# A change to a kernel

A Trainium2 kernel in Tile for eight cores. Each change is traced through the code before it is run; then its result is given, and at the end why.

## The inputs

From the reference program:

~~~python
kernel_name = 'mk_xattn_ffn_d1_seqx_r2_35db0b'
~~~

The reference program's inputs, by name, type and shape, before any split over the cores:

~~~text
x: bfloat16 [8, 1024, 512]
ctx_1024: bfloat16 [8, 64, 512]
L0_xattn_ln_l_w: bfloat16 [512]
L0_xattn_ln_l_b: bfloat16 [512]
L0_xattn_ln_c_w: bfloat16 [512]
L0_xattn_ln_c_b: bfloat16 [512]
L0_xattn_Wq: bfloat16 [512, 1024]
L0_xattn_Wkv: bfloat16 [512, 2048]
L0_xattn_Wo: bfloat16 [1024, 512]
L0_xattn_bo: bfloat16 [512]
L0_ffn_clip_x: bfloat16 [1]
L0_ffn_clip_down: bfloat16 [1]
L0_ffn_w_gate: bfloat16 [1408, 512]
L0_ffn_w_up: bfloat16 [1408, 512]
L0_ffn_w_down: bfloat16 [512, 1408]
~~~

## The kernel

This version passes the check below.

~~~python
from concourse import bass, mybir
from concourse.libnrt import (
    PhysicalAddress,
    get_dma_mask_from_physical,
    logical_to_physical_core_id,
)
F32 = mybir.dt.float32
BF16 = mybir.dt.bfloat16
I16 = mybir.dt.int16
ALU = mybir.AluOpType
ACT = mybir.ActivationFunctionType
AX = mybir.AxisListType
ENG = mybir.EngineType
P = 128
TOK = 1024
NT = TOK // P
DIM = 512
KD = DIM // P
H = 16
D = 64
S = 64
INNER = H * D
FF = 1408
NI = FF // P
EPS = 1e-5
QMAX = 127.0
GROUPS = [list(range(8))]
PW = 4 * KD * P
PD = NI * 64
O_SC = PW + PD
O_SD = O_SC + 8
PAY = O_SD + 2 * 64
def input_shard_spec():
    ax = ("core_a", "core_b", "hbm")
    return {
        "x": (ax, None, None),
        "ctx_1024": (ax, None, None),
        "L0_ffn_w_down": (ax, None),
    }
class Region:
    def __init__(self, pool, at):
        self.pool, self.at = pool, at
    def tile(self, shape, dtype, name):
        n = mybir.dt.size(dtype)
        for d in shape[1:]:
            n *= d
        off = self.at
        self.at += -(-n // 32) * 32
        return self.pool.tile(shape, dtype, name=name, offset=off)
def kernel(tc, ins, outs):
    nc = tc.nc
    out = outs[0]
    x_d = ins["x"][0]
    ctx_d = ins["ctx_1024"][0]
    PSUM = bass.MemoryType.PSUM
    pid_sp = nc.sync.partition_id()
    with (
        tc.tile_pool(name="const", bufs=1) as cp,
        tc.tile_pool(name="small", bufs=2) as sp,
        tc.tile_pool(name="big", bufs=1) as big_pool,
    ):
        lnv = cp.tile([16, P], BF16, name="lnv")
        for n, key in enumerate(("ln_c_w", "ln_c_b", "ln_l_w", "ln_l_b")):
            (nc.sync if n == 0 else nc.scalar).dma_start(
                lnv[4 * n:4 * n + 4, :], ins["L0_xattn_" + key][:].rearrange("(k p) -> k p", p=P)
            )
        clips = cp.tile([1, 2], BF16, name="clips")
        nc.scalar.dma_start(clips[:, 0:1], ins["L0_ffn_clip_x"][:].unsqueeze(0))
        nc.scalar.dma_start(clips[:, 1:2], ins["L0_ffn_clip_down"][:].unsqueeze(0))
        ident = cp.tile([P, P], BF16, name="ident")
        nc.gpsimd.memset(ident[:], 0.0)
        nc.gpsimd.affine_select(
            out=ident[:], in_=ident[:], compare_op=ALU.not_equal, fill=1.0, base=0,
            pattern=[[-1, P]], channel_multiplier=1,
        )
        ones_row = cp.tile([1, P], F32, name="ones_row")
        nc.gpsimd.memset(ones_row[:], 1.0)
        frac = cp.tile([1, P], BF16, name="frac")
        nc.gpsimd.memset(frac[:], 0.5)
        nhalf = cp.tile([P, NT], F32, name="nhalf")
        nc.gpsimd.memset(nhalf[:], -0.5)
        identf = cp.tile([P, P], F32, name="identf")
        ones64 = cp.tile([64, P], F32, name="ones64")
        x2 = cp.tile([P, NT, DIM], F32, name="x2")
        am = cp.tile([P, NT], F32, name="am")
        wall = cp.tile([P, 8, PAY], BF16, name="wall")
        sig = cp.tile([1, 2], F32, name="sig")
        sgr = cp.tile([1, 2, P], F32, name="sgr")
        gx = cp.tile([1, 8], F32, name="gx")
        gh = cp.tile([1, 8], F32, name="gh")
        dummy = cp.tile([1, 2], F32, name="dummy")
        big = big_pool
        pa = Region(big, 16 * 1024)
        with (
            tc.tile_pool(name="wk", bufs=2) as wk,
            tc.tile_pool(name="psA", bufs=2, space=PSUM) as ps,
        ):
            def ps_sc(shape, dtype):
                return ps.tile(shape, dtype, name="sc", tag="sc", bufs=4)
            def ps_et(shape, dtype):
                return ps.tile(shape, dtype, name="et", tag="et", bufs=2)
            def ps_av(shape, dtype):
                return ps.tile(shape, dtype, name="av", tag="av", bufs=2)
            ctx = pa.tile([S, DIM], BF16, name="ctx")
            nc.sync.dma_start(ctx[:], ctx_d)
            x = pa.tile([P, NT, DIM], BF16, name="x")
            xr = x_d.rearrange("(p t) d -> p t d", p=P)
            nc.sync.dma_start(x[:, 0:2, :], xr[:, 0:2, :])
            nc.sync.dma_start(x[:, 2:4, :], xr[:, 2:4, :])
            wkv_d = ins["L0_xattn_Wkv"][:, :].rearrange("(k p) n -> p k n", p=P)
            wq_d = ins["L0_xattn_Wq"][:, :].rearrange("(k p) n -> p k n", p=P)
            wq = big_pool.tile([P, KD, INNER], BF16, name="wq", offset=0)
            wk_s = big_pool.tile([P, KD, INNER], BF16, name="wk_s", offset=8 * 1024)
            nc.sync.dma_start(wk_s[:], wkv_d[:, :, 0:INNER])
            nc.sync.dma_start(wq[:], wq_d)
            nc.sync.dma_start(x[:, 4:8, :], xr[:, 4:8, :])
            w4 = pa.tile([P, 4, DIM], BF16, name="w4")
            t1 = 8 + pid_sp * 3 // 8
            for n, key in enumerate(("L0_ffn_w_gate", "L0_ffn_w_up")):
                wd = ins[key]
                nc.sync.dma_start(w4[:, 2 * n, :], wd[bass.ds(pid_sp * P, P), :])
                nc.sync.dma_start(w4[:, 2 * n + 1, :], wd[bass.ds(t1 * P, P), :])
            wdn = pa.tile([64, FF], BF16, name="wdn")
            nc.sync.dma_start(wdn[:], ins["L0_ffn_w_down"][:, :])
            wv_s = pa.tile([P, KD, INNER], BF16, name="wv_s")
            nc.sync.dma_start(wv_s[:], wkv_d[:, :, INNER:2 * INNER])
            bo = pa.tile([1, DIM], BF16, name="bo")
            nc.sync.dma_start(bo[:], ins["L0_xattn_bo"][:].unsqueeze(0))
            wo = pa.tile([P, 8, DIM], BF16, name="wo")
            nc.sync.dma_start(wo[:], ins["L0_xattn_Wo"][:, :].rearrange("(k p) n -> p k n", p=P))
            warm = pa.tile([P, DIM], BF16, name="warm")
            nc.vector.memset(warm[:], 0.0)
            def keep_warm(n, ps_=None):
                pw = (ps_ or ps_av)([P, DIM], F32)
                for _ in range(n):
                    nc.tensor.matmul(pw[:], warm[:, 0:P], warm[:], start=True, stop=True)
            kb = pa.tile([P, 8, P], BF16, name="kb")
            vb = pa.tile([P, 8, P], BF16, name="vb")
            nc.gpsimd.memset(kb[:], 0.0)
            nc.gpsimd.tensor_copy(identf[:], ident[:])
            nc.gpsimd.memset(ones64[:], 1.0)
            nc.gpsimd.memset(vb[:], 0.0)
            latT = pa.tile([P, KD, TOK], BF16, name="latT")
            lat = pa.tile([P, NT, DIM], BF16, name="lat")
            mv = pa.tile([P, NT, 2], F32, name="mv")
            rs = pa.tile([P, NT], F32, name="rs")
            lnp = pa.tile([P, 16], F32, name="lnp")
            ctxT = pa.tile([P, KD, S], BF16, name="ctxT")
            wqT = pa.tile([P, 8, DIM], BF16, name="wqT")
            a_s = pa.tile([P, KD, S * H], BF16, name="a_s")
            b_s = pa.tile([P, 8, DIM], BF16, name="b_s")
            pay = pa.tile([P, PAY], BF16, name="pay")
            payf = pay[:].bitcast(F32)
            es, scs, eTs = {}, {}, {}
            stats, pavs = {}, {}
            sq = pa.tile([P, DIM], BF16, name="sq")
            nm = pa.tile([P, NT], F32, name="nm")
            ss = pa.tile([P, NT], F32, name="ss")
            nmr = pa.tile([P, NT], F32, name="nmr")
            RD = DIM ** -0.5
            def lat_stats(t0, n):
                for t in range(t0, t0 + n):
                    st = sp.tile([P, 6], F32, name="st_x")
                    nc.vector.bn_stats(st[:], x[:, t, :])
                    nc.vector.bn_aggr(mv[:, t, :], st[:])
                sl = slice(t0, t0 + n)
                nc.vector.tensor_scalar(rs[:, sl], mv[:, sl, 1], 1.0 + EPS, EPS * EPS, ALU.mult, ALU.add)
                nc.gpsimd.tensor_tensor(rs[:, sl], rs[:, sl], nhalf[:, sl], ALU.pow)
            def lat_sums(t0, n):
                for t in range(t0, t0 + n):
                    nc.scalar.activation(sq[:], x[:, t, :], ACT.Copy, accum_out=mv[:, t, 0:1])
                sl = slice(t0, t0 + n)
                nc.gpsimd.tensor_scalar(nm[:, sl], mv[:, sl, 0], -RD / DIM, None, ALU.mult)
                nc.gpsimd.tensor_scalar(mv[:, sl, 0], mv[:, sl, 0], 1.0 / DIM, None, ALU.mult)
            def lat_squares(t0, n):
                for t in range(t0, t0 + n):
                    nc.scalar.activation(
                        sq[:], x[:, t, :], ACT.Square, scale=RD, bias=nm[:, t:t + 1], accum_out=mv[:, t, 1:2]
                    )
                sl = slice(t0, t0 + n)
                nc.gpsimd.tensor_scalar(rs[:, sl], mv[:, sl, 1], 1.0 + EPS, EPS * EPS, ALU.mult, ALU.add)
                nc.gpsimd.tensor_tensor(rs[:, sl], rs[:, sl], nhalf[:, sl], ALU.pow)
            def lat_norm(t0, n, engine=nc.vector):
                for t in range(t0, t0 + n):
                    engine.tensor_scalar(
                        lat[:, t, :], x[:, t, :], mv[:, t, 0:1], rs[:, t:t + 1], ALU.subtract, ALU.mult
                    )
            def lat_trans(t0, n):
                per = 1024 // (n * P)
                for k0 in range(0, KD, per):
                    pt = ps_et([P, per, n * P], BF16)
                    for kk in range(per):
                        for tt in range(n):
                            nc.tensor.transpose(
                                pt[:, kk, tt * P:(tt + 1) * P], lat[:, t0 + tt, (k0 + kk) * P:(k0 + kk + 1) * P],
                                ident[:],
                            )
                    for kk in range(per):
                        k = k0 + kk
                        nc.scalar.activation(
                            latT[:, k, t0 * P:(t0 + n) * P], pt[:, kk, :], ACT.Identity,
                            scale=lnp[:, 8 + k:9 + k], bias=lnp[:, 12 + k:13 + k],
                        )
            def kv_blocks(dst, wsrc, scl):
                pk = ps_sc([P, 8, S], F32)
                for m in range(8):
                    for k in range(KD):
                        nc.tensor.matmul(
                            pk[:, m, :], wsrc[:, k, m * P:(m + 1) * P], ctxT[:, k, :],
                            start=(k == 0), stop=(k == KD - 1),
                        )
                d4 = dst[:].rearrange("p m (s b) -> p m s b", b=2)
                if dst is vb:
                    nc.scalar.mul(d4[0:64, :, :, 0], pk[0:64], scl)
                else:
                    nc.vector.tensor_scalar(d4[0:64, :, :, 0], pk[0:64], scl, None, ALU.mult)
                nc.scalar.mul(d4[64:128, :, :, 1], pk[64:128], scl)
            def make_v():
                kv_blocks(vb, wv_s, 1.0)
            def make_b():
                for m in range(8):
                    pq = (ps_av if m % 2 == 0 else ps_et)([P, DIM], F32)
                    nc.tensor.matmul(pq[:], vb[:, m, :], wo[:, m, :], start=True, stop=(m > 0))
                    if m == 0:
                        nc.tensor.matmul(pq[:], frac[:], bo[:], start=False, stop=True)
                    nc.scalar.copy(b_s[:, m, :], pq[:])
            def scores(g):
                t0, n = groups[g]
                scs[g] = []
                es[g] = wk.tile([P, 1, S * H], BF16, name="e", bufs=6)
                for j in range(n):
                    t = t0 + j
                    hfs = [ps_sc([P, 512], F32) for _ in range(2)]
                    scs[g].append(hfs)
                    for k in range(KD):
                        for hf in range(2):
                            nc.tensor.matmul(
                                hfs[hf][:], latT[:, k, t * P:(t + 1) * P],
                                a_s[:, k, 512 * hf:512 * hf + 512],
                                start=(k == 0), stop=(k == KD - 1),
                            )
            def copy_scores(g):
                nc.scalar.copy(es[g][:, 0, 0:512], scs[g][0][0][:])
            def clip_scores(g):
                yield lambda: nc.vector.tensor_scalar(
                    es[g][:, 0, 512:1024], scs[g][0][1][:], 11.0, -11.0, ALU.min, ALU.max
                )
            def views(g):
                q = 8 * groups[g][1]
                ef = es[g][:, 0:groups[g][1], :].rearrange("p g c -> p (g c)")
                return q, ef, ef.rearrange("p (m s b) -> p m s b", m=q, b=2)
            def sub_max(g):
                q, ef, e4 = views(g)
                mx_t = wk.tile([P, 8, 32, 2], BF16, name="mx")
                mx = mx_t[:, 0:q]
                tt = nc.vector.tensor_tensor
                yield lambda: nc.vector.tensor_scalar(
                    ef[:, 0:512], ef[:, 0:512], 11.0, -11.0, ALU.min, ALU.max
                )
                yield lambda: tt(mx, e4[:, :, 0:32, :], e4[:, :, 32:64, :], ALU.max)
                for w in (16, 8, 4, 2, 1):
                    yield lambda: tt(mx[:, :, 0:w, :], mx[:, :, 0:w, :], mx[:, :, w:2 * w, :], ALU.max)
                yield lambda: tt(e4, e4, mx[:, :, 0:1, :].to_broadcast([P, q, S, 2]), ALU.subtract)
            def exponent(g):
                q, ef, e4 = views(g)
                nc.scalar.activation(ef, ef, ACT.Exp)
            def normalize(g):
                q, ef, e4 = views(g)
                tt = nc.vector.tensor_tensor
                sm_t = wk.tile([P, 8, 32, 2], BF16, name="sm")
                sm = sm_t[:, 0:q]
                sf_t = wk.tile([P, 8, 8, 2], F32, name="sf")
                sf = sf_t[:, 0:q]
                ri = wk.tile([P, 8, 1, 2], F32, name="ri")
                rib = wk.tile([P, 8, 1, 2], BF16, name="rib")
                yield lambda: tt(sm, e4[:, :, 0:32, :], e4[:, :, 32:64, :], ALU.add)
                yield lambda: tt(sm[:, :, 0:16, :], sm[:, :, 0:16, :], sm[:, :, 16:32, :], ALU.add)
                yield lambda: tt(sf, sm[:, :, 0:8, :], sm[:, :, 8:16, :], ALU.add)
                for w in (4, 2, 1):
                    yield lambda: tt(sf[:, :, 0:w, :], sf[:, :, 0:w, :], sf[:, :, w:2 * w, :], ALU.add)
                yield lambda: nc.vector.reciprocal(ri[:, 0:q], sf[:, :, 0:1, :])
                yield lambda: nc.vector.tensor_copy(rib[:, 0:q], ri[:, 0:q])
                yield lambda: tt(e4, e4, rib[:, 0:q].to_broadcast([P, q, S, 2]), ALU.mult)
            def in_turn(*lists):
                lists = list(lists)
                while lists:
                    for li in list(lists):
                        op = next(li, None)
                        if op is None:
                            lists.remove(li)
                        else:
                            op()
            def flip(g):
                e = es.pop(g)
                pet = ps_et([P, 8, P], BF16)
                for m in range(8):
                    nc.tensor.transpose(pet[:, m, :], e[:, 0, m * P:(m + 1) * P], ident[:])
                eT = wk.tile([P, 8, P], BF16, name="eT", bufs=3)
                if g < NT - 1:
                    nc.scalar.copy(eT[:], pet[:])
                else:
                    nc.scalar.copy(eT[:, 0:4, :], pet[:, 0:4, :])
                    nc.vector.tensor_copy(eT[:, 4:8, :], pet[:, 4:8, :])
                    keep_warm(6, ps_sc)
                eTs[g] = [eT]
            def attend(g):
                t0, n = groups[g]
                for j in range(n):
                    t = t0 + j
                    pav = ps_av([P, DIM], F32)
                    nc.tensor.matmul(pav[:], ident[:], x[:, t, :], start=True, stop=False)
                    for m in range(8):
                        nc.tensor.matmul(pav[:], eTs[g][j][:, m, :], b_s[:, m, :], start=False, stop=(m == 7))
                    pavs[t] = pav
            def copy_x2(t):
                c = slice(t, t + 1)
                if t in BN:
                    st = sp.tile([P, 6], F32, name="st_2")
                    nc.vector.bn_stats(st[:], pavs[t][:])
                    nc.vector.bn_aggr(mv[:, t, :], st[:])
                    nc.scalar.copy(x2[:, t, :], pavs[t][:])
                    nc.vector.tensor_scalar(ss[:, c], mv[:, t, 1:2], EPS, None, ALU.add)
                    nc.gpsimd.tensor_tensor(ss[:, c], ss[:, c], nhalf[:, c], ALU.pow)
                else:
                    nc.scalar.activation(x2[:, t, :], pavs.pop(t)[:], ACT.Identity, accum_out=nm[:, c])
                    nc.gpsimd.tensor_scalar(nm[:, c], nm[:, c], -RD / DIM, None, ALU.mult)
            def ln_stats(t):
                c = slice(t, t + 1)
                nc.scalar.activation(
                    sq[:], x2[:, t, :], ACT.Square, scale=RD, bias=nm[:, c], accum_out=ss[:, c]
                )
                nc.gpsimd.tensor_scalar(ss[:, c], ss[:, c], EPS, None, ALU.add)
                nc.gpsimd.tensor_tensor(ss[:, c], ss[:, c], nhalf[:, c], ALU.pow)
                nc.gpsimd.tensor_scalar(nmr[:, c], nm[:, c], 1.0 / RD, ss[:, c], ALU.mult, ALU.mult)
            def ln_norm(t):
                c = slice(t, t + 1)
                nc.gpsimd.tensor_scalar(xn[:, t, :], x2[:, t, :], ss[:, c], nmr[:, c], ALU.mult, ALU.add)
            def ln_max(t):
                nc.vector.tensor_reduce(
                    am[:, t:t + 1], xn[:, t, :], AX.X, ALU.max, apply_absolute_value=True
                )
            BN = (6, 7)
            groups = [(t, 1) for t in range(NT)]
            NG = len(groups)
            with tc.manual_schedule(engines={ENG.PE, ENG.Activation, ENG.DVE, ENG.Pool}):
                nc.scalar.activation(sig[:], clips[:], ACT.Sigmoid)
                nc.scalar.activation(dummy[:], ones_row[:, 0:2], ACT.Exp)
                keep_warm(9)
                st = sp.tile([S, 6], F32, name="st_c")
                nc.vector.bn_stats(st[:], ctx[:])
                mvc = sp.tile([S, 2], F32, name="mvc")
                nc.vector.bn_aggr(mvc[:], st[:])
                rc = sp.tile([S, 1], F32, name="rc")
                nc.vector.tensor_scalar(rc[:], mvc[:, 1:2], EPS, None, ALU.add)
                nc.gpsimd.tensor_tensor(rc[:], rc[:], nhalf[0:S, 0:1], ALU.pow)
                lat_stats(0, 2)
                pt = ps_et([P, 16], BF16)
                nc.tensor.transpose(pt[:], lnv[:], ident[0:16, 0:16])
                nc.vector.tensor_copy(lnp[:], pt[:])
                cn = pa.tile([S, DIM], BF16, name="cn")
                nc.vector.tensor_scalar(cn[:], ctx[:], mvc[:, 0:1], rc[:], ALU.subtract, ALU.mult)
                pt = ps_et([P, KD, S], BF16)
                for k in range(KD):
                    nc.tensor.transpose(pt[:, k, :], cn[:, k * P:(k + 1) * P], ident[0:S, 0:S])
                lat_norm(0, 2)
                for k in range(KD):
                    nc.vector.tensor_scalar(
                        ctxT[:, k, :], pt[:, k, :], lnp[:, k:k + 1], lnp[:, 4 + k:5 + k], ALU.mult, ALU.add
                    )
                lat_trans(0, 2)
                lat_stats(2, 2)
                keep_warm(3)
                kv_blocks(kb, wk_s, D ** -0.5)
                lat_norm(2, 2)
                keep_warm(4)
                for g in range(4):
                    pt = ps_et([P, 2, KD, P], BF16)
                    for mm in range(2):
                        for k in range(KD):
                            m = 2 * g + mm
                            nc.tensor.transpose(pt[:, mm, k, :], wq[:, k, m * P:(m + 1) * P], ident[:])
                    o = wqT[:, 2 * g:2 * g + 2, :].rearrange("p m c -> p (m c)")
                    i_ = pt[:].rearrange("p m k c -> p (m k c)")
                    if g % 2 == 0:
                        nc.vector.tensor_copy(o, i_)
                    else:
                        nc.scalar.copy(o, i_)
                for g in range(2):
                    for k in range(KD):
                        pq = ps_sc([P, 4, P], F32)
                        for mm in range(4):
                            m = 4 * g + mm
                            nc.tensor.matmul(
                                pq[:, mm, :], wqT[:, m, k * P:(k + 1) * P], kb[:, m, :], start=True, stop=True
                            )
                        o = a_s[:, k, 512 * g:512 * g + 512]
                        i_ = pq[:].rearrange("p a c -> p (a c)")
                        if k % 2 == 0:
                            nc.vector.tensor_copy(o, i_)
                        else:
                            nc.scalar.copy(o, i_)
                wam = pa.tile([P, 4], F32, name="wam")
                wsc = payf[:, O_SC // 2:O_SC // 2 + 4]
                winv = pa.tile([P, 4], F32, name="winv")
                wi = pa.tile([P, 4, DIM], I16, name="wi")
                dam = pa.tile([64, 1], F32, name="dam")
                dam2 = pa.tile([64, 2], F32, name="dam2")
                dsc = pa.tile([64, 1], F32, name="dsc")
                dinv = pa.tile([64, 1], F32, name="dinv")
                di = pa.tile([64, FF], I16, name="di")
                ddg = pa.tile([64, 64], F32, name="ddg")
                def weights_absmax():
                    for j in range(4):
                        yield lambda: nc.vector.tensor_reduce(
                            wam[:, j:j + 1], w4[:, j, :], AX.X, ALU.max, apply_absolute_value=True
                        )
                        if j % 2 == 1:
                            h_ = slice(j // 2 * (FF // 2), (j // 2 + 1) * (FF // 2))
                            yield lambda: nc.vector.tensor_reduce(
                                dam2[:, j // 2:j // 2 + 1], wdn[:, h_], AX.X, ALU.max, apply_absolute_value=True
                            )
                def weights_scale():
                    nc.vector.tensor_tensor(dam[:], dam2[:, 0:1], dam2[:, 1:2], ALU.max)
                    nc.vector.tensor_scalar(wsc, wam[:], 1.0 / QMAX, None, ALU.mult)
                    nc.vector.tensor_scalar(dsc[:], dam[:], 1.0 / QMAX, None, ALU.mult)
                    nc.vector.reciprocal(winv[:], wsc)
                    nc.vector.reciprocal(dinv[:], dsc[:])
                    nc.vector.tensor_scalar(ddg[:], identf[0:64, 0:64], dsc[:], None, ALU.mult)
                def weights_quant(j0, j1):
                    for j in range(j0, j1):
                        nc.gpsimd.tensor_scalar(wi[:, j, :], w4[:, j, :], winv[:, j:j + 1], None, ALU.mult)
                    if j0 == 0:
                        nc.scalar.mul(di[:], wdn[:], dinv[:])
                def weights_clip():
                    nc.vector.tensor_scalar(w4[:], wi[:], QMAX, -QMAX - 1.0, ALU.min, ALU.max)
                    nc.vector.tensor_scalar(wdn[:], di[:], QMAX, -QMAX - 1.0, ALU.min, ALU.max)
                def weights_flip(g):
                    if g < 2:
                        pt = ps_et([P, 2, KD, P], BF16)
                        for jj in range(2):
                            for k in range(KD):
                                nc.tensor.transpose(
                                    pt[:, jj, k, :], w4[:, 2 * g + jj, k * P:(k + 1) * P], ident[:]
                                )
                        return lambda: nc.scalar.copy(
                            pay[:, 2 * g * DIM:(2 * g + 2) * DIM], pt[:].rearrange("p j k c -> p (j k c)")
                        )
                    pt = ps_et([P, NI, 64], BF16)
                    for c in range(NI):
                        nc.tensor.transpose(pt[:, c, :], wdn[:, c * P:(c + 1) * P], ident[0:64, 0:64])
                    return lambda: nc.scalar.copy(pay[:, PW:PW + PD], pt[:].rearrange("p i c -> p (i c)"))
                def weights_scale_row():
                    pq = ps_av([P, 64], F32)
                    nc.tensor.matmul(pq[:], ones64[:], ddg[:], start=True, stop=True)
                    nc.scalar.copy(payf[:, O_SD // 2:O_SD // 2 + 64], pq[:])
                def weights_send():
                    with tc.collective(replica_groups=GROUPS, shared_outs=[wall[:]], sems=1) as cc:
                        (recv,) = cc.sems
                        inc = cc.remote_dma_broadcast_einops(
                            wall[:], pay[:], remote_sem=recv, repeat="R p f -> S p R f"
                        )
                        cc.wait_inc(recv, inc, acquire=[wall[:]])
                xn = big_pool.tile([P, NT, DIM], F32, name="xn", offset=0)
                am7 = pa.tile([P, 1], F32, name="am7")
                none = iter(())
                wmax = weights_absmax()
                on = lambda t: 0 <= t < NT
                lat_sums(4, 2)
                scores(0)
                copy_scores(0)
                in_turn(wmax)
                in_turn(clip_scores(0))
                weights_scale()
                lat_trans(2, 2)
                lat_squares(4, 2)
                scores(1)
                copy_scores(1)
                in_turn(sub_max(0))
                in_turn(clip_scores(1))
                lat_sums(6, 2)
                weights_quant(0, 2)
                scores(2)
                late = []
                for i in range(7):
                    in_turn(
                        normalize(i - 1) if on(i - 1) else none,
                        sub_max(i + 1) if on(i + 1) else none,
                        clip_scores(i + 2) if on(i + 2) else none,
                    )
                    exponent(i)
                    if i == 0:
                        lat_norm(4, 2)
                        lat_squares(6, 2)
                        weights_quant(2, 4)
                    if i == 1:
                        lat_norm(6, 2)
                    if i == 2:
                        weights_clip()
                    if 0 <= i - 2 <= 3:
                        flip(i - 2)
                    for f in late:
                        f()
                    late = []
                    if on(i + 2):
                        copy_scores(i + 2)
                    if on(i - 3):
                        copy_x2(i - 3)
                    if on(i - 4):
                        ln_stats(i - 4)
                    if on(i - 5):
                        ln_norm(i - 5)
                    if i == 0:
                        make_v()
                    if on(i + 3):
                        scores(i + 3)
                    if i == 0:
                        lat_trans(4, 2)
                    if i == 1:
                        make_b()
                        weights_scale_row()
                        lat_trans(6, 2)
                    if on(i - 2):
                        attend(i - 2)
                    if i in (2, 3, 4):
                        late.append(weights_flip(i - 2))
                    if i == 5:
                        weights_send()
                    if i >= 5:
                        flip(i - 1)
                exponent(7)
                in_turn(normalize(6), normalize(7))
                attend(5)
                copy_x2(4)
                ln_stats(3)
                ln_norm(2)
                flip(6)
                ln_stats(4)
                copy_x2(5)
                flip(7)
                attend(6)
                ln_max(0)
                for w_ in range(2):
                    nc.vector.tensor_scalar(
                        sgr[:, w_, :], ones_row[:], sig[:, w_:w_ + 1], 1.0 / QMAX, ALU.mult, ALU.mult
                    )
                ln_max(1)
                ln_max(2)
                ln_norm(3)
                ln_norm(4)
                ln_stats(5)
                attend(7)
                copy_x2(6)
                ln_norm(5)
                ln_max(3)
                nc.vector.tensor_scalar(
                    xn[:, 6, :], pavs[6][:], mv[:, 6, 0:1], ss[:, 6:7], ALU.subtract, ALU.mult
                )
                copy_x2(7)
                d7 = pa.tile([P, DIM], F32, name="d7")
                nc.vector.tensor_scalar(d7[:], pavs[7][:], mv[:, 7, 0:1], None, ALU.subtract)
                ln_max(6)
                nc.vector.tensor_reduce(am7[:], d7[:], AX.X, ALU.max, apply_absolute_value=True)
                ln_max(4)
                nc.vector.tensor_tensor(am[:, 7:8], am7[:], ss[:, 7:8], ALU.mult)
                ln_max(5)
                nc.scalar.mul(xn[:, 7, :], d7[:], ss[:, 7:8])
                nc.scalar.activation(dummy[:], ones_row[:, 0:2], ACT.Silu)
        def global_scale(vec, gbuf, which, pst):
            v1 = sp.tile([P, 1], F32, name="v1")
            nc.vector.tensor_reduce(v1[:], vec, AX.X, ALU.max)
            ptr = pst.tile([1, P], F32, name="ptr", tag="pt")
            nc.tensor.transpose(ptr[:], v1[:], identf[:])
            lm = cp.tile([1, 1], F32, name=f"lm{which}")
            nc.vector.tensor_reduce(lm[:], ptr[:], AX.X, ALU.max)
            with tc.collective(replica_groups=GROUPS, shared_outs=[gbuf[:]], sems=1) as cc:
                (recv,) = cc.sems
                inc = cc.remote_dma_broadcast_einops(gbuf[:], lm[:], remote_sem=recv, repeat="R p c -> S p (R c)")
                cc.wait_inc(recv, inc, acquire=[gbuf[:]])
            pb = pst.tile([P, 8], F32, name="pb", tag="pt")
            nc.tensor.matmul(pb[:], sgr[:, which, :], gbuf[:], start=True, stop=True)
            sb = cp.tile([P, 2], F32, name=f"sb{which}")
            nc.vector.tensor_reduce(sb[:, 0:1], pb[:], AX.X, ALU.max)
            nc.vector.reciprocal(sb[:, 1:2], sb[:, 0:1])
            return sb
        wallf = wall[:].rearrange("p r f -> p (r f)").bitcast(F32).rearrange("p (r f) -> p r f", r=8)
        recv_buf = None
        with (
            tc.tile_pool(name="wk2", bufs=2) as wk2,
            tc.tile_pool(name="ps_t2", bufs=2, space=PSUM) as ps_t2,
            tc.tile_pool(name="ps_g", bufs=3, space=PSUM) as ps_g,
        ):
            pb_ = Region(big_pool, 56 * 1024)
            sx = global_scale(am[:], gx, 0, ps_t2)
            xqT = big_pool.tile([P, KD, TOK], BF16, name="xqT", offset=16 * 1024)
            for t in range(NT):
                qi = wk2.tile([P, DIM], I16, name="qi")
                nc.vector.tensor_scalar(qi[:], xn[:, t, :], sx[:, 1:2], None, ALU.mult)
                qb = wk2.tile([P, DIM], BF16, name="qb")
                nc.vector.tensor_scalar(qb[:], qi[:], QMAX, -QMAX - 1.0, ALU.min, ALU.max)
                pt = ps_t2.tile([P, KD, P], BF16, name="pt", tag="pt")
                for k in range(KD):
                    nc.tensor.transpose(pt[:, k, :], qb[:, k * P:(k + 1) * P], ident[:])
                nc.scalar.copy(xqT[:, :, t * P:(t + 1) * P], pt[:])
            wsx = pb_.tile([P, 8, 4], F32, name="wsx")
            nc.vector.tensor_scalar(
                wsx[:], wallf[:, :, O_SC // 2:O_SC // 2 + 4], sx[:, 0:1], None, ALU.mult
            )
            def slot(i):
                return (i, 0) if i < 8 else (3 * (i - 8), 1)
            hb = pb_.tile([P, NI, TOK], BF16, name="hb")
            hm = pb_.tile([P, NI, 2], F32, name="hm")
            for hf in range(2):
                tok = slice(512 * hf, 512 * hf + 512)
                for i in range(NI):
                    r, e_ = slot(i)
                    pg = ps_g.tile([P, 512], F32, name="pg")
                    pu = ps_g.tile([P, 512], F32, name="pu")
                    for dst, base in ((pg, e_), (pu, 2 + e_)):
                        for k in range(KD):
                            o = base * DIM + k * P
                            nc.tensor.matmul(
                                dst[:], wall[:, r, o:o + P], xqT[:, k, tok], start=(k == 0), stop=(k == KD - 1)
                            )
                    sl = wk2.tile([P, 512], F32, name="sl")
                    nc.scalar.activation(sl[:], pg[:], ACT.Silu, scale=wsx[:, r, e_:e_ + 1])
                    nc.vector.scalar_tensor_tensor(
                        hb[:, i, tok], pu[:], wsx[:, r, 2 + e_:3 + e_], sl[:], ALU.mult, ALU.mult
                    )
                    nc.vector.tensor_reduce(
                        hm[:, i, hf:hf + 1], hb[:, i, tok], AX.X, ALU.max, apply_absolute_value=True
                    )
            sh = global_scale(hm[:].rearrange("p i h -> p (i h)"), gh, 1, ps_t2)
            sdh = pb_.tile([P, 8, 64], F32, name="sdh")
            ob = pb_.tile([P, NT, DIM], BF16, name="ob")
            hq = pb_.tile([P, NI, TOK], BF16, name="hq")
            outr = out.rearrange("b (p t) d -> p b t d", p=P)
            recv_buf = big_pool.tile([P, NT, 7, DIM], BF16, name="recv_buf", offset=0)
            his, pds = {}, {}
            def h_round(t, engine, i0, i1):
                if i0 == 0:
                    his[t] = wk2.tile([P, NI, P], I16, name="hi", bufs=3)
                o, i_ = his[t][:, i0:i1, :], hb[:, i0:i1, t * P:(t + 1) * P]
                if engine is nc.scalar:
                    nc.scalar.activation(o, i_, ACT.Copy, scale=sh[:, 1:2])
                else:
                    nc.vector.tensor_scalar(o, i_, sh[:, 1:2], None, ALU.mult)
            def h_clip(t, i0, i1):
                nc.vector.tensor_scalar(
                    hq[:, i0:i1, t * P:(t + 1) * P], his[t][:, i0:i1, :], QMAX, -QMAX - 1.0, ALU.min, ALU.max
                )
            def down(t):
                pds[t] = pd = ps_g.tile([P, DIM], F32, name="pd", tag="pg")
                for i in range(NI):
                    nc.tensor.matmul(
                        pd[:], hq[:, i, t * P:(t + 1) * P], wall[:, :, PW + i * 64:PW + (i + 1) * 64],
                        start=(i == 0), stop=(i == NI - 1),
                    )
            def finish_tile(t):
                tmp = wk2.tile([P, DIM], F32, name="tmp")
                nc.vector.tensor_tensor(tmp[:], pds.pop(t)[:], sdh[:].rearrange("p r c -> p (r c)"), ALU.mult)
                nc.vector.tensor_tensor(ob[:, t, :], tmp[:], x2[:, t, :], ALU.add)
            with tc.manual_schedule(engines={ENG.PE, ENG.Activation, ENG.DVE}):
                h_round(0, nc.scalar, 0, 5)
                h_round(0, nc.vector, 5, NI)
                h_clip(0, 0, 5)
                h_clip(0, 5, NI)
                nc.vector.tensor_scalar(
                    sdh[:], wallf[:, :, O_SD // 2:O_SD // 2 + 64], sh[:, 0:1], None, ALU.mult
                )
                h_round(1, nc.scalar, 0, NI)
                h_clip(1, 0, NI)
                h_round(2, nc.scalar, 0, NI)
                for t in range(NT):
                    down(t)
                    if t + 2 < NT:
                        h_clip(t + 2, 0, NI)
                    if t + 3 < NT:
                        h_round(t + 3, nc.scalar, 0, NI)
                    finish_tile(t)
                    nc.scalar.dma_start(outr[:, 0, t, :], ob[:, t, :])
            with tc.collective(replica_groups=GROUPS, shared_outs=[recv_buf[:]], sems=NT) as cc:
                for arm in tc.SwitchCoreId([ENG.Pool, ENG.SP], n=128):
                    rank = arm.logical % 8
                    base = arm.logical - rank
                    phys = [logical_to_physical_core_id(base + r, arm.node_id_4) for r in range(8)]
                    masks = [get_dma_mask_from_physical(int(arm) % 128 if r == rank else phys[r], phys[0]) for r in range(8)]
                    if rank == 0:
                        cc.wait_entry_barrier(synchronizes=[recv_buf[:]])
                        for t in range(NT):
                            n = sum(bin(masks[r]).count("1") for r in range(1, 8))
                            cc.wait_inc(cc.sems[t], n, acquire=[recv_buf[:, t, :, :]])
                            nc.sync.dma_start(outr[:, 1:8, t, :], recv_buf[:, t, :, :])
                    else:
                        pa0 = PhysicalAddress.from_phys(phys[0], node_id=arm.node_id_4)
                        for t in range(NT):
                            cc.remote_dma(
                                recv_buf[:, t, rank - 1, :], ob[:, t, :], remote_sem=cc.sems[t],
                                pid=pa0.pnc, routing_id=pa0.rid, dma_engine_mask=masks[rank],
                            )
~~~

## The check

Each version is built for the chip and then run in the instruction-level simulator with its race detector on. The run must end, and the outputs must be finite and agree with the reference within bounds. A version can fail by a data race, a semaphore race, a deadlock, NaN or inf, wrong values, a read of memory that it has not written, or a refusal by the build. The simulator fills memory that was never written with NaN and refuses most reads of bytes that still belong to an earlier tile. Tile gives a tile its slot at its first write; tiles of one tag take their slots in the order in which the code first writes them, while other ready work may be reordered; a deadlock over slots is found when the kernel is built.

## Change 1, to the kernel above

~~~diff
--- before.py
+++ after.py
@@ -1,3 +1,4 @@
+import itertools
 from concourse import bass, mybir
 from concourse.libnrt import (
     PhysicalAddress,
@@ -106,13 +107,16 @@
             x = pa.tile([P, NT, DIM], BF16, name="x")
             xr = x_d.rearrange("(p t) d -> p t d", p=P)
             nc.sync.dma_start(x[:, 0:2, :], xr[:, 0:2, :])
-            nc.sync.dma_start(x[:, 2:4, :], xr[:, 2:4, :])
             wkv_d = ins["L0_xattn_Wkv"][:, :].rearrange("(k p) n -> p k n", p=P)
             wq_d = ins["L0_xattn_Wq"][:, :].rearrange("(k p) n -> p k n", p=P)
             wq = big_pool.tile([P, KD, INNER], BF16, name="wq", offset=0)
             wk_s = big_pool.tile([P, KD, INNER], BF16, name="wk_s", offset=8 * 1024)
-            nc.sync.dma_start(wk_s[:], wkv_d[:, :, 0:INNER])
             nc.sync.dma_start(wq[:], wq_d)
+            for h_ in range(2):
+                nc.sync.dma_start(
+                    wk_s[:, :, 512 * h_:512 * h_ + 512], wkv_d[:, :, 512 * h_:512 * h_ + 512]
+                )
+            nc.sync.dma_start(x[:, 2:4, :], xr[:, 2:4, :])
             nc.sync.dma_start(x[:, 4:8, :], xr[:, 4:8, :])
             w4 = pa.tile([P, 4, DIM], BF16, name="w4")
             t1 = 8 + pid_sp * 3 // 8
@@ -201,24 +205,25 @@
                             latT[:, k, t0 * P:(t0 + n) * P], pt[:, kk, :], ACT.Identity,
                             scale=lnp[:, 8 + k:9 + k], bias=lnp[:, 12 + k:13 + k],
                         )
-            def kv_blocks(dst, wsrc, scl):
-                pk = ps_sc([P, 8, S], F32)
-                for m in range(8):
+            def kv_blocks(dst, wsrc, scl, m0, m1):
+                n = m1 - m0
+                pk = ps_sc([P, n, S], F32)
+                for m in range(m0, m1):
                     for k in range(KD):
                         nc.tensor.matmul(
-                            pk[:, m, :], wsrc[:, k, m * P:(m + 1) * P], ctxT[:, k, :],
+                            pk[:, m - m0, :], wsrc[:, k, m * P:(m + 1) * P], ctxT[:, k, :],
                             start=(k == 0), stop=(k == KD - 1),
                         )
-                d4 = dst[:].rearrange("p m (s b) -> p m s b", b=2)
+                d4 = dst[:, m0:m1, :].rearrange("p m (s b) -> p m s b", b=2)
                 if dst is vb:
                     nc.scalar.mul(d4[0:64, :, :, 0], pk[0:64], scl)
                 else:
                     nc.vector.tensor_scalar(d4[0:64, :, :, 0], pk[0:64], scl, None, ALU.mult)
                 nc.scalar.mul(d4[64:128, :, :, 1], pk[64:128], scl)
             def make_v():
-                kv_blocks(vb, wv_s, 1.0)
-            def make_b():
-                for m in range(8):
+                kv_blocks(vb, wv_s, 1.0, 0, 8)
+            def make_b(m0, m1):
+                for m in range(m0, m1):
                     pq = (ps_av if m % 2 == 0 else ps_et)([P, DIM], F32)
                     nc.tensor.matmul(pq[:], vb[:, m, :], wo[:, m, :], start=True, stop=(m > 0))
                     if m == 0:
@@ -367,13 +372,7 @@
                     nc.vector.tensor_scalar(
                         ctxT[:, k, :], pt[:, k, :], lnp[:, k:k + 1], lnp[:, 4 + k:5 + k], ALU.mult, ALU.add
                     )
-                lat_trans(0, 2)
-                lat_stats(2, 2)
-                keep_warm(3)
-                kv_blocks(kb, wk_s, D ** -0.5)
-                lat_norm(2, 2)
-                keep_warm(4)
-                for g in range(4):
+                def wq_trans(g):
                     pt = ps_et([P, 2, KD, P], BF16)
                     for mm in range(2):
                         for k in range(KD):
@@ -385,6 +384,15 @@
                         nc.vector.tensor_copy(o, i_)
                     else:
                         nc.scalar.copy(o, i_)
+                wq_trans(0)
+                wq_trans(1)
+                kv_blocks(kb, wk_s, D ** -0.5, 0, 4)
+                wq_trans(2)
+                wq_trans(3)
+                lat_trans(0, 2)
+                kv_blocks(kb, wk_s, D ** -0.5, 4, 8)
+                lat_stats(2, 2)
+                lat_norm(2, 2)
                 for g in range(2):
                     for k in range(KD):
                         pq = ps_sc([P, 4, P], F32)
@@ -409,30 +417,30 @@
                 dinv = pa.tile([64, 1], F32, name="dinv")
                 di = pa.tile([64, FF], I16, name="di")
                 ddg = pa.tile([64, 64], F32, name="ddg")
-                def weights_absmax():
-                    for j in range(4):
+                def gate_up_absmax(j0, j1):
+                    for j in range(j0, j1):
                         yield lambda: nc.vector.tensor_reduce(
                             wam[:, j:j + 1], w4[:, j, :], AX.X, ALU.max, apply_absolute_value=True
                         )
-                        if j % 2 == 1:
-                            h_ = slice(j // 2 * (FF // 2), (j // 2 + 1) * (FF // 2))
-                            yield lambda: nc.vector.tensor_reduce(
-                                dam2[:, j // 2:j // 2 + 1], wdn[:, h_], AX.X, ALU.max, apply_absolute_value=True
-                            )
-                def weights_scale():
+                def gate_up_scale():
+                    nc.vector.tensor_scalar(wsc, wam[:], 1.0 / QMAX, None, ALU.mult)
+                    nc.vector.reciprocal(winv[:], wsc)
+                    for j in range(4):
+                        nc.gpsimd.tensor_scalar(wi[:, j, :], w4[:, j, :], winv[:, j:j + 1], None, ALU.mult)
+                def gate_up_clip():
+                    nc.vector.tensor_scalar(w4[:], wi[:], QMAX, -QMAX - 1.0, ALU.min, ALU.max)
+                def down_absmax(j):
+                    h_ = slice(j * (FF // 2), (j + 1) * (FF // 2))
+                    nc.vector.tensor_reduce(
+                        dam2[:, j:j + 1], wdn[:, h_], AX.X, ALU.max, apply_absolute_value=True
+                    )
+                def down_scale():
                     nc.vector.tensor_tensor(dam[:], dam2[:, 0:1], dam2[:, 1:2], ALU.max)
-                    nc.vector.tensor_scalar(wsc, wam[:], 1.0 / QMAX, None, ALU.mult)
                     nc.vector.tensor_scalar(dsc[:], dam[:], 1.0 / QMAX, None, ALU.mult)
-                    nc.vector.reciprocal(winv[:], wsc)
                     nc.vector.reciprocal(dinv[:], dsc[:])
                     nc.vector.tensor_scalar(ddg[:], identf[0:64, 0:64], dsc[:], None, ALU.mult)
-                def weights_quant(j0, j1):
-                    for j in range(j0, j1):
-                        nc.gpsimd.tensor_scalar(wi[:, j, :], w4[:, j, :], winv[:, j:j + 1], None, ALU.mult)
-                    if j0 == 0:
-                        nc.scalar.mul(di[:], wdn[:], dinv[:])
-                def weights_clip():
-                    nc.vector.tensor_scalar(w4[:], wi[:], QMAX, -QMAX - 1.0, ALU.min, ALU.max)
+                    nc.scalar.mul(di[:], wdn[:], dinv[:])
+                def down_clip():
                     nc.vector.tensor_scalar(wdn[:], di[:], QMAX, -QMAX - 1.0, ALU.min, ALU.max)
                 def weights_flip(g):
                     if g < 2:
@@ -463,95 +471,98 @@
                 xn = big_pool.tile([P, NT, DIM], F32, name="xn", offset=0)
                 am7 = pa.tile([P, 1], F32, name="am7")
                 none = iter(())
-                wmax = weights_absmax()
                 on = lambda t: 0 <= t < NT
+                late = []
+                S_AT = {0: 3, 1: 4, 2: 5, 3: 6}
+                def step(i):
+                    if on(i - 1):
+                        flip(i - 1)
+                    for f in late:
+                        f()
+                    late.clear()
+                    if i == 5:
+                        scores(7)
+                    if on(i + 2):
+                        copy_scores(i + 2)
+                        in_turn(clip_scores(i + 2))
+                    if i == 0:
+                        lat_squares(6, 2)
+                    if i == 1:
+                        lat_norm(6, 2)
+                        down_absmax(0)
+                    if i == 2:
+                        gate_up_clip()
+                        down_absmax(1)
+                        down_scale()
+                    if i == 3:
+                        down_clip()
+                    if on(i - 5):
+                        ln_max(i - 5)
+                    m_ops = sub_max(i + 1) if on(i + 1) else none
+                    for _ in range(2):
+                        in_turn(itertools.islice(m_ops, 1))
+                    in_turn(normalize(i), m_ops)
+                    if i == 0:
+                        lat_norm(4, 2)
+                    if on(i - 2):
+                        copy_x2(i - 2)
+                    if on(i - 3):
+                        ln_stats(i - 3)
+                    if on(i - 4):
+                        ln_norm(i - 4)
+                    if i == 0:
+                        make_v()
+                    if i == 1:
+                        make_b(4, 8)
+                    if i in S_AT:
+                        scores(S_AT[i])
+                    if i in (0, 2):
+                        lat_trans(4 + i, 2)
+                    if i == 0:
+                        make_b(0, 4)
+                    if i in (3, 4):
+                        late.append(weights_flip(i - 3))
+                    if i == 4:
+                        late.append(weights_flip(2))
+                    if on(i - 1):
+                        attend(i - 1)
+                    if i == 4:
+                        weights_scale_row()
+                    if on(i + 1):
+                        exponent(i + 1)
                 lat_sums(4, 2)
                 scores(0)
                 copy_scores(0)
-                in_turn(wmax)
+                in_turn(gate_up_absmax(0, 3))
                 in_turn(clip_scores(0))
-                weights_scale()
                 lat_trans(2, 2)
-                lat_squares(4, 2)
                 scores(1)
                 copy_scores(1)
-                in_turn(sub_max(0))
+                in_turn(sub_max(0), gate_up_absmax(3, 4))
+                exponent(0)
+                gate_up_scale()
                 in_turn(clip_scores(1))
+                lat_squares(4, 2)
                 lat_sums(6, 2)
-                weights_quant(0, 2)
                 scores(2)
-                late = []
-                for i in range(7):
-                    in_turn(
-                        normalize(i - 1) if on(i - 1) else none,
-                        sub_max(i + 1) if on(i + 1) else none,
-                        clip_scores(i + 2) if on(i + 2) else none,
-                    )
-                    exponent(i)
-                    if i == 0:
-                        lat_norm(4, 2)
-                        lat_squares(6, 2)
-                        weights_quant(2, 4)
-                    if i == 1:
-                        lat_norm(6, 2)
-                    if i == 2:
-                        weights_clip()
-                    if 0 <= i - 2 <= 3:
-                        flip(i - 2)
-                    for f in late:
-                        f()
-                    late = []
-                    if on(i + 2):
-                        copy_scores(i + 2)
-                    if on(i - 3):
-                        copy_x2(i - 3)
-                    if on(i - 4):
-                        ln_stats(i - 4)
-                    if on(i - 5):
-                        ln_norm(i - 5)
-                    if i == 0:
-                        make_v()
-                    if on(i + 3):
-                        scores(i + 3)
-                    if i == 0:
-                        lat_trans(4, 2)
-                    if i == 1:
-                        make_b()
-                        weights_scale_row()
-                        lat_trans(6, 2)
-                    if on(i - 2):
-                        attend(i - 2)
-                    if i in (2, 3, 4):
-                        late.append(weights_flip(i - 2))
-                    if i == 5:
-                        weights_send()
-                    if i >= 5:
-                        flip(i - 1)
-                exponent(7)
-                in_turn(normalize(6), normalize(7))
-                attend(5)
-                copy_x2(4)
-                ln_stats(3)
-                ln_norm(2)
-                flip(6)
-                ln_stats(4)
-                copy_x2(5)
+                for i in range(5):
+                    step(i)
+            with tc.manual_schedule(engines={ENG.PE, ENG.Activation, ENG.DVE}):
+                step(5)
+                weights_send()
+                step(6)
+                step(7)
+                copy_x2(6)
+                ln_stats(5)
+                ln_norm(4)
                 flip(7)
-                attend(6)
-                ln_max(0)
+                ln_max(3)
                 for w_ in range(2):
                     nc.vector.tensor_scalar(
                         sgr[:, w_, :], ones_row[:], sig[:, w_:w_ + 1], 1.0 / QMAX, ALU.mult, ALU.mult
                     )
-                ln_max(1)
-                ln_max(2)
-                ln_norm(3)
-                ln_norm(4)
-                ln_stats(5)
                 attend(7)
-                copy_x2(6)
                 ln_norm(5)
-                ln_max(3)
                 nc.vector.tensor_scalar(
                     xn[:, 6, :], pavs[6][:], mv[:, 6, 0:1], ss[:, 6:7], ALU.subtract, ALU.mult
                 )
~~~

### Trace

1. Hunks, in order.
 - `import itertools` is added.
 - Loads: `x[:, 2:4, :]` moves after `wq` and `wk_s`; `wk_s` loads in two 512-column halves.
 - `kv_blocks` gains `m0, m1`, so its `pk` (tag sc) is `[P, n, S]`; `make_b` gains a range (tags av and et).
 - The wq transposes become `wq_trans(g)` (tag et), interleaved with two `kv_blocks` halves; two `keep_warm` calls go.
 - The weight helpers split into `gate_up_*` and `down_*` (`wam`, `wi`, `winv`, `dam2`, `di`, `w4`, `wdn`).
 - The main loop becomes `step(i)`, with its own order of flips, scores, copies and late weight copies. Steps 5 to 7 and the tail sit in a second `manual_schedule` without Pool.

2. Loads. Do the halves cover `wk_s`? `512 * h_:512 * h_ + 512` with h_=0 and 1 gives columns 0:512 and 512:1024, the whole INNER=1024. `x[:, 2:4, :]` is still written ahead of `lat_stats(2, 2)`. All of `x` is loaded by three copies: 0:2, 2:4 and 4:8. Nothing is missing.

3. `kv_blocks`. For m0=4, m1=8: n=4, `pk[:, m - m0, :]` runs 0..3, and `dst[:, 4:8, :]` takes the matching blocks. For `make_v`, n=8 gives 8·64·4 = 2048 bytes, one bank. Both `kb` halves precede the `a_s` matmuls that read `kb[:, m, :]` for m 0..7. `wq_trans(0..3)` fills `wqT` before the same matmuls. Shapes and order hold.

4. Are names and producers in place? `gate_up_absmax(0, 3)` writes `wam` columns 0..2, and `gate_up_absmax(3, 4)` column 3, before `gate_up_scale()` reads `wam[:]`. `down_absmax(0)` is in step 1, and `down_absmax(1)` and `down_scale()` in step 2, so `dam2` and `di` are complete before `down_clip()` in step 3. `gate_up_clip()` in step 2 precedes `weights_flip(0)` in step 3. `none` is an exhausted iterator, safe under `islice`. The removed helpers are called nowhere.

5. Does each score have its latent tiles? scores(3) in step 0 uses `lat_trans(2, 2)` from before the loop. scores(4) in step 1 uses `lat_trans(4, 2)` from step 0. scores(6) in step 3 uses `lat_trans(6, 2)` from step 2, whose `lat_norm(6, 2)` was in step 1. scores(7) comes in step 5, just before `copy_scores(7)`. Every producer is earlier in the code.

6. Tag sc, 4 slots. Here a slot deadlock needs a first write whose slot is released only by that same instruction or by one later in the code. Before `make_v` in step 0, scores(0) and (1) have been copied and clipped, and `copy_scores(2)` and its clip come earlier in step 0. Then `make_v` takes one slot and scores(3) two. In step 1, `copy_scores(3)` and clip precede scores(4). At most two score tiles are live at a new allocation, so sc is sound.

7. Tag av, 2 slots. `attend(i-1)` allocates one `pav` per step and `copy_x2(i-2)` has read the earlier one in that step. In step 4, attend(3) holds one and `weights_scale_row()` takes the other, copied at once. In step 5, `copy_x2(3)` precedes attend(4). The tail has pavs[6] and pavs[7] live together, which is two. It fits.

8. Tag et, 2 slots (`tag="et", bufs=2`). The transient users (`wq_trans`, `lat_trans`, `make_b` odd m, `flip`) have their evacuating copies issued within the same call. The exception is `weights_flip`, which writes `pt` by PE transposes and returns a lambda; the ACT copy that reads `pt` is issued only when the lambda runs. How many such tiles can be held when `flip` asks for a slot?
 - Step 3: `late.append(weights_flip(i - 3))` with i=3 holds one et tile.
 - Step 4: first `flip(3)` takes the second slot and its `nc.scalar.copy(eT[:], pet[:])` frees it; then `for f in late: f()` copies weights_flip(0). Both slots are free.
 - Still step 4: `if i in (3, 4)` issues weights_flip(1), and `if i == 4: late.append(weights_flip(2))` issues another. Now both slots are held, with two copies pending in `late`. attend(3), `weights_scale_row` and exponent(5) follow; none of them runs the lambdas.

9. Step 5 opens with `if on(i - 1): flip(i - 1)`, that is flip(4), ahead of `for f in late: f()`. flip(4) calls `ps_et([P, 8, P], BF16)`, and its first transpose on PE needs a third et slot. Both slots are released only after the lambda copies to `pay`, which are ACT instructions. On ACT, flip(4)'s `nc.scalar.copy(eT[:], pet[:])` (4 < NT - 1, so the ACT branch) stands before those lambda copies. ACT thus waits for PE's transposes of `pet`, PE waits for an et slot, and the slot waits for the ACT copies queued behind. That is a cycle.

10. Can something break it? The second `manual_schedule` still names `ENG.PE` and `ENG.Activation`, so both keep code order there, and the block boundary issues no lambda. Could the slots be larger in number? sc 4 + et 2 + av 2 fill the 8 PSUM banks which the Trainium skill's PSUM page gives per partition, and `bufs=2` is explicit. Could weights_flip(1) be read earlier? Its only reader is the lambda. The earlier code held one late tile at a time, so its flip had the second slot. The cycle stands on every schedule.

11. Remaining places. `xn` at offset 0 overlays `wq` and `wk_s`, whose last readers come long before ln_norm(0) in step 4. `e` has 6 buffers, and copy_scores(7) in step 5 reuses the slot of e(1), flipped in step 2. b_s blocks 0..7 are complete before attend(0): `make_b(0, 4)` in step 0 and `make_b(4, 8)` in step 1. ln_max(0) in step 5 follows ln_norm(0) in step 4. No other fault appears.

12. Weighing. The one fault is certain: two late weight tiles fill tag et in step 4, and flip(4) demands a third before the copies that release them. The scheduler should find this slot deadlock when the kernel is built, ahead of any run. The forecast is deadlock.

Verdict before the run: it deadlocks (chance of passing: 4 in 100).

### Result

The version deadlocked.

~~~text
concourse.bass_interp.DeadlockException: Deadlock detected!
Tile et_881 (needed by I-882, InstMatmult from kernel.py::302) is waiting for a slot of tag 'et' (without tag= or offset=, a tile's tag is its name) of pool 'psA' (bufs=2); all of that tag's slots are held by et_843, et_852.
If the tiles on a line above must be live at the same time, raise bufs= for their tag or give some of them another tag.
Core 0, ins I-883, InstMatmult from kernel.py::302 deadlocked waiting for instruction I-882, InstMatmult from kernel.py::302 to start in instruction I-883
Core 0, ins I-884, InstMatmult from kernel.py::302 deadlocked waiting for instruction I-883, InstMatmult from kernel.py::302 to start in instruction I-884
Core 0, ins I-886, InstMatmult from kernel.py::302 deadlocked waiting for instruction I-885, InstMatmult from kernels/tile_own_1
~~~

## Trying a fix

Steps 8 and 9 found it: likely et_881 is the tile of flip(4), and et_843 and et_852 those of weights_flip(1) and weights_flip(2). The repair issues the `late` copies before `flip(i - 1)`; this keeps the new schedule. The message is cut at its end.

~~~diff
--- before.py
+++ after.py
@@ -476,9 +476,9 @@
                 S_AT = {0: 3, 1: 4, 2: 5, 3: 6}
                 def step(i):
-                    if on(i - 1):
-                        flip(i - 1)
                     for f in late:
                         f()
                     late.clear()
+                    if on(i - 1):
+                        flip(i - 1)
                     if i == 5:
                         scores(7)
~~~

In step 5 both copies to `pay` now stand on ACT ahead of flip(4), and they wait only for PE transposes issued in step 4, so both et slots come free. In step 4 the copy of weights_flip(0) precedes flip(3), which is equally sound. No tile is added, and `weights_send()` still follows the copies. The sc and av counts hold. The remaining risk is a later fault, in the second schedule block or in the values, that the build error hid. Chance of passing: 88 in 100.

The patched version passed the check.

The pass confirms that issuing the `late` copies before `flip(i - 1)` lets the build and the simulated run finish; the patched version was not run on a chip. This cures the fault and keeps the rest of the change. In steps 4 and 5 the `eT` copy now stands behind the `pay` copies on ACT, an ordering given up. Calling the lambdas at the end of `step(4)` is another place to mend, untested.

## Why change 1 failed

The deciding rule, from the message and the code: a tile waits for a free slot of its tag, so the instruction that releases the slot may not stand, on an engine that keeps code order, behind an instruction that waits for that tile's contents.

The original kernel also ran `flip(i - 2)` before `late`, but only one `weights_flip` was pending, which left the second slot, and its extra `flip(i - 1)` came after `late`.

On a chip. The build stops while the instructions are being ordered, so no program exists and nothing reaches a chip.

The trace in hindsight. The forecast of a deadlock was right. Steps 8 and 9 decided it and hold, and so does step 10's bank sum of 4 + 2 + 2 = 8 with its account of one late tile at a time in the earlier code. The patched version passed with the slot counts unchanged, which bears out that the order of the copies was the fault and that it hid no second one that the check finds.

To carry over. When a change defers the evacuating copy of PSUM tiles in a fixed schedule, count the tiles of that tag still unread at each new allocation. Where they fill all its slots, check that a deferred copy that releases one stands, on its own engine, before every instruction that waits for the new tile.
